# A change to a kernel

A Trainium2 kernel in raw Bass. Each change is traced through the code before it is run; then its result is given, and at the end why.

## The inputs

From the reference program:

~~~python
kernel_name = 'mk_adj_resnorm_d2_adj_r2_d4aa5c'
~~~

The reference program's inputs, by name, type and shape:

~~~text
x: float32 [16, 512, 128]
adj: int32 [16, 512, 512]
L0_gnn_weight: float32 [3, 128, 128]
L0_gnn_w_ih: float32 [384, 128]
L0_gnn_w_hh: float32 [384, 128]
L0_gnn_b_ih: float32 [384]
L0_gnn_b_hh: float32 [384]
L1_gnn_W: float32 [128, 128]
L1_gnn_a: float32 [256, 1]
~~~

## The kernel

This version passes the check below. Parts that the changes do not touch are left out, as marked.

~~~python
from contextlib import ExitStack
import concourse.bass as bass
from concourse import mybir
def gnn_gat_kernel(nc, x, adj, weight, w_ih, w_hh, b_ih, b_hh, gat_w, gat_a, out):
    f32, f32r, bf16, i32 = mybir.dt.float32, mybir.dt.float32r, mybir.dt.bfloat16, mybir.dt.int32
    ALU, ACT = mybir.AluOpType, mybir.ActivationFunctionType
    B, N, D = x.shape
    P = 128
    NT = N // P
    LAYERS = weight.shape[0]
    GATES = 3
    RING = 5
    LAG = LAYERS
    BIG = float(2 ** 53)
    ALPHA = 0.2
    EPS = 1e-5
    def is_int(t):
        return not isinstance(t, bass.RuntimeValue)
    def has_layer(t, k):
# ... lines 20 to 25 stand in the diff
        q = LAYERS * t - LAYERS + (LAYERS - 1 - k)
        if is_int(t):
            q += (1 if t == 0 else 0) - (1 if t == B + 1 else 0)
        return q
    def turn(t, k):
        return 2 * t - 2 + k
    def split_count(t, k):
        return 2 * t + (1 - k)
    x_t = x.rearrange("b (s p) d -> b p s d", p=P)
    adj_t = adj.rearrange("b (s p) n -> b p s n", p=P)
    out_t = out.rearrange("b (s p) d -> b p s d", p=P)
    ctx = ExitStack()
    with ctx:
        def sb(name, shape, dt=f32):
            return ctx.enter_context(nc.sbuf_tensor(name, shape, dt))
        def sem(name):
            return ctx.enter_context(nc.semaphore(name))
        ident = sb("ident", [P, P])
        ident_r = sb("ident_r", [P, P], f32r)
        mask_eye = sb("mask_eye", [P, P], bf16)
        w_nat = sb("w_nat", [P, LAYERS, D])
        wih_nat = sb("wih_nat", [P, GATES, D])
        whh_nat = sb("whh_nat", [P, GATES, D])
        rows = sb("rows", [8, P])
        cols = sb("cols", [P, 8])
        w_T = sb("w_T", [P, LAYERS, D])
        wih_T = sb("wih_T", [P, GATES * D])
        gatw = sb("gatw", [P, D])
        gatw_T = sb("gatw_T", [P, D])
        a_wide = sb("a_wide", [P, 2, P])
        whh_hi = sb("whh_hi", [P, GATES * D], f32r)
        whh_lo = sb("whh_lo", [P, GATES * D], f32r)
        wc_hi = sb("wc_hi", [P, LAYERS, GATES * D], f32r)
        wc_lo = sb("wc_lo", [P, LAYERS, GATES * D], f32r)
        wa1_hi = sb("wa1_hi", [P, P], f32r)
        wa1_lo = sb("wa1_lo", [P, P], f32r)
        wa2x4 = sb("wa2x4", [P, D])
# ... lines 63 to 66 left out
        x_nat = sb("x_nat", [P, NT, D])
        x_res = sb("x_res", [P, NT, D])
        adj_in = sb("adj_in", [P, NT, N], i32)
        edge = sb("edge", [P, RING, NT, N], f32r)
        off = sb("off", [P, RING, NT, N], bf16)
        hT = sb("hT", [P, LAYERS + 1, N])
        hT_hi = sb("hT_hi", [P, LAYERS, N], f32r)
        hT_lo = sb("hT_lo", [P, LAYERS, N], f32r)
        h_nat = sb("h_nat", [P, LAYERS, 2, NT * D], f32r)
# ... lines 76 to 85 left out
        y1 = sb("y1", [P, NT, D])
        y2 = sb("y2", [P, NT, D])
# ... lines 88 to 91 left out
        x1 = sb("x1", [P, NT, D])
        x1T_hi = sb("x1T_hi", [P, N], f32r)
        x1T_lo = sb("x1T_lo", [P, N], f32r)
        s2_junk = sb("s2_junk", [P, NT, D])
        s2x4 = sb("s2x4", [P, NT])
        relu4 = sb("relu4", [P, 2, N])
        neg_e = sb("neg_e", [P, 2, N])
        neg_max = sb("neg_max", [P, NT])
        prob = sb("prob", [P, NT, N])
        col_sum = sb("col_sum", [P, NT])
        inv_sum = sb("inv_sum", [P, NT])
        x1_div = sb("x1_div", [P, NT, D])
        yT = sb("yT", [P, N])
        elu_q = sb("elu_q", [P, NT * D])
        elu_e = sb("elu_e", [P, NT * D])
        res = sb("res", [P, NT * D])
        out_nat = sb("out_nat", [P, NT, D])
# ... lines 109 to 114 left out
        p_in = bank("p_in")
        p_turn = bank("p_turn", 2 * N, f32r)
        p_gat = bank("p_gat")
        p_xT = p_turn[:, 0:N].bitcast(f32)
        p_odd = p_turn[:, N:2 * N].bitcast(f32)
        p_score = [p_gat[:, :], p_odd]
# ... lines 121 to 128 left out
        x_in = sem("x_in")
        x_res_in = sem("x_res_in")
        adj_loaded = sem("adj_loaded")
        edge_made = sem("edge_made")
        off_made = sem("off_made")
        x_hi_made = sem("x_hi_made")
        x_lo_made = sem("x_lo_made")
        xT_turned = sem("xT_turned")
        xT_kept = sem("xT_kept")
        xT_hi_made = sem("xT_hi_made")
        xT_lo_made = sem("xT_lo_made")
        agg_done = sem("agg_done")
# ... lines 141 to 144 left out
        r_done = sem("r_done")
# ... lines 146 to 150 left out
        t2_made = sem("t2_made")
        n_tanh = sem("n_tanh")
        d_made = sem("d_made")
        e_made = sem("e_made")
        h_made = sem("h_made")
        h_hi_made = sem("h_hi_made")
        h_lo_made = sem("h_lo_made")
        nat_turned = sem("nat_turned")
        nat_kept = sem("nat_kept")
# ... lines 160 to 171 stand in the diff
        x1T_lo_made = sem("x1T_lo_made")
        s2_made = sem("s2_made")
        score_done = sem("score_done")
        relu_done = sem("relu_done")
        nege_made = sem("nege_made")
        exp_done = sem("exp_done")
        inv_made = sem("inv_made")
        div_made = sem("div_made")
        att_done = sem("att_done")
        yT_kept = sem("yT_kept")
        gat_done = sem("gat_done")
        q_made = sem("q_made")
        elu_exp = sem("elu_exp")
        res_made = sem("res_made")
        out_made = sem("out_made")
# ... lines 187 to 197 stand in the diff
            def load_adj(b):
                sp.dma_start(adj_in[:, :, :], adj_t[b]).then_inc(adj_loaded, 16)
            sp.dma_start(x_nat[:, :, :], x_t[0]).then_inc(x_in, 16)
            load_adj(0)
            loads = [(w_nat[:, :, :], weight.rearrange("l d e -> d l e")),
                     (wih_nat[:, :, :], w_ih.rearrange("(g p) e -> p g e", p=P)),
                     (whh_nat[:, :, :], w_hh.rearrange("(g p) e -> p g e", p=P)),
                     (rows[0:3, :], b_ih.rearrange("(g p) -> g p", p=P)),
                     (rows[3:6, :], b_hh.rearrange("(g p) -> g p", p=P)),
                     (rows[6:8, :], gat_a.rearrange("(g p) o -> g (p o)", p=P)),
                     (gatw[:, :], gat_w)]
            for dst, src in loads:
                sp.dma_start(dst, src).then_inc(const_in, 16)
            def store(b):
                sp.wait_ge(out_made, b + 1)
                sp.dma_start(out_t[b], out_nat[:, :, :]).then_inc(stored, 16)
            def iteration(t):
                if has_layer(t + 1, 0):
                    sp.wait_ge(xT_turned, t + 1)
                    sp.wait_ge(x_lo_made, t + 1)
                    sp.dma_start(x_nat[:, :, :], x_t[t + 1]).then_inc(x_in, 16)
                    sp.wait_ge(edge_made, t + 1)
                    sp.wait_ge(off_made, t + 1)
                    load_adj(t + 1)
                if has_gat(t + 1):
                    if not is_int(t) or t - LAG >= 0:
                        sp.wait_ge(y1_made, t - LAG + 1)
                    sp.dma_start(x_res[:, :, :], x_t[t + 1 - LAG]).then_inc(x_res_in, 16)
                if not is_int(t) or t - LAG >= 1:
                    store(t - LAG - 1)
            for t in range(LAG + 1):
                iteration(t)
            with sp.Fori(LAG + 1, B - 1) as t:
                iteration(t)
            for t in range(B - 1, B + LAG):
                iteration(t)
            store(B - 1)
            sp.wait_ge(stored, 16 * B)
        @block.gpsimd
        def _(pool):
            nc.gpsimd.memset(ident[:, :], 0.0).then_inc(made_ident, 1)
            nc.gpsimd.memset(mask_eye[:, :], 0.0).then_inc(made_ident, 1)
            pool.wait_ge(made_ident, 2)
            for m, v in ((ident, 1.0), (mask_eye, -BIG)):
                nc.gpsimd.affine_select(out=m[:, :], in_=m[:, :], compare_op=ALU.not_equal, fill=v, base=0,
                                        pattern=[[-1, P]], channel_multiplier=1).then_inc(made_ident, 1)
            nc.gpsimd.memset(minus_half[:, :], -0.5).then_inc(made_ident, 1)
            nc.gpsimd.memset(eps[:, :], EPS).then_inc(made_ident, 1)
# ... lines 246 to 262 stand in the diff
                nc.tensor.matmul(dst, w_lo, r_hi, start=start, stop=False)
                nc.tensor.matmul(dst, w_hi, r_lo, start=False, stop=False)
                return nc.tensor.matmul(dst, w_hi, r_hi, start=False, stop=stop)
            pe.wait_ge(made_ident, 5)
            pe.wait_ge(const_in, 16 * 7)
            for k in range(LAYERS):
                nc.tensor.transpose(p_agg[:, k * P:(k + 1) * P], w_nat[:, k, :], ident[:, :])
            nc.tensor.transpose(p_agg[:, 3 * P:4 * P], gatw[:, :], ident[:, :]).then_inc(const_turned, 1)
            for g in range(GATES):
                nc.tensor.transpose(p_hn[:, g * P:(g + 1) * P], wih_nat[:, g, :], ident[:, :])
            nc.tensor.transpose(p_hn[:, 3 * P:3 * P + 8], rows[:, :], ident[0:8, 0:8]).then_inc(const_turned, 1)
            for g in range(GATES):
                last = nc.tensor.transpose(p_r[:, g * P:(g + 1) * P], whh_nat[:, g, :], ident[:, :])
            last.then_inc(const_turned, 1)
            pe.wait_ge(const_kept, 6)
            for k, dst in enumerate((p_z, p_in, p_gat)):
                nc.tensor.matmul(dst[:, 0:GATES * D], w_T[:, k, :], wih_T[:, :], start=True, stop=True)\
                    .then_inc(const_mul, 1)
            nc.tensor.matmul(p_xT[:, 0:P], gatw_T[:, :], a_wide[:, 0, :], start=True, stop=True)\
                .then_inc(const_mul, 1)
            nc.tensor.matmul(p_odd[:, 0:D], a_wide[:, 1, :], gatw_T[:, :], start=True, stop=True)\
# ... lines 284 to 299 stand in the diff
                        last = nc.tensor.matmul(p_agg[:, :], h_nat[:, k, part, s * D:(s + 1) * D],
                                                edge[:, b % RING, s, :],
                                                start=(s == 0 and part == 1), stop=(s == NT - 1 and part == 0))
                last.then_inc(agg_done, 1)
                if k == 0:
                    pe.wait_ge(xT_hi_made, b + 1)
                    pe.wait_ge(xT_lo_made, b + 1)
# ... lines 307 to 330 stand in the diff
                src = t - 1 if k == 0 else t
                pe.wait_ge(h_hi_made, split_count(src, k))
                pe.wait_ge(h_lo_made, split_count(src, k))
                if k == 0:
                    if not is_int(t) or t >= 2:
                        pe.wait_ge(nat_kept, turn(t - 1, 1) + 1)
                    else:
                        pe.wait_ge(xT_lo_made, t)
                else:
                    if has_layer(t, 0):
                        pe.wait_ge(xT_lo_made, t + 1)
                    pe.wait_ge(nat_kept, turn(t, 0) + 1)
                    if has_gat(t):
                        pe.wait_ge(nege_made, NT * (t - LAG) + NT)
                for part, src_T in ((0, hT_hi), (1, hT_lo)):
                    for s in range(NT):
# ... lines 347 to 352 stand in the diff
                    pe.wait_ge(h_made, slot(t - 1, 2) + 1)
                    if not is_int(t) or b > 0:
                        pe.wait_ge(yT_kept, b)
                    for s in range(NT):
                        last = nc.tensor.transpose(p_gat[:, s * P:(s + 1) * P], hT[:, LAYERS, s * P:(s + 1) * P],
# ... lines 358 to 365 stand in the diff
                    for s in range(NT):
# ... lines 367 to 373 stand in the diff
                        pe.wait_ge(nat_kept, turn(t, 0) + 1)
                    for s in range(NT):
# ... lines 376 to 406 stand in the diff
                    for s in range(NT):
                        last = nc.tensor.matmul(p_in[:, s * D:(s + 1) * D], yT[:, s * P:(s + 1) * P], gatw[:, :],
                                                start=True, stop=True)
                    last.then_inc(gat_done, 1)
            run(pe, iteration)
        @block.scalar
        def _(act):
            act.wait_ge(const_turned, 1)
            nc.scalar.activation(w_T[:, :, :], p_agg[:, 0:3 * P].rearrange("p (l d) -> p l d", l=LAYERS),
                                 ACT.Identity).then_inc(const_kept, 1)
            nc.scalar.activation(gatw_T[:, :], p_agg[:, 3 * P:4 * P], ACT.Identity).then_inc(const_kept, 1)
            act.wait_ge(const_turned, 2)
            nc.scalar.activation(wih_T[:, :], p_hn[:, 0:GATES * D], ACT.Identity).then_inc(const_kept, 1)
            nc.scalar.activation(cols[:, :], p_hn[:, 3 * P:3 * P + 8], ACT.Identity).then_inc(const_kept, 1)
            act.wait_ge(const_turned, 3)
            nc.scalar.activation(whh_hi[:, :], p_r[:, 0:GATES * D], ACT.Identity).then_inc(const_hi, 1)
            for k, src in enumerate((p_z, p_in, p_gat)):
                act.wait_ge(const_mul, k + 1)
                nc.scalar.activation(wc_hi[:, k, :], src[:, 0:GATES * D], ACT.Identity).then_inc(const_hi, 1)
            act.wait_ge(const_mul, 4)
            nc.scalar.activation(wa1_hi[:, :], p_xT[:, 0:P], ACT.Identity).then_inc(const_hi, 1)
            act.wait_ge(const_mul, 5)
            nc.scalar.activation(wa2x4[:, :], p_odd[:, 0:D], ACT.Identity, scale=4.0).then_inc(const_hi, 1)
            act.wait_ge(made_const, 3)
            act.wait_ge(const_kept, 6)
# ... lines 432 to 510 stand in the diff
            dve.wait_ge(made_ident, 5)
            nc.vector.tensor_copy(ident_r[:, :], ident[:, :]).then_inc(made_const, 1)
            dve.wait_ge(const_kept, 4)
            for g in range(2):
                nc.vector.tensor_copy(a_wide[:, g, :], cols[:, 6 + g:7 + g].broadcast_to([P, P]))\
                    .then_inc(const_kept, 1)
            nc.vector.tensor_tensor(t1[:, 0:2], cols[:, 0:2], cols[:, 3:5], ALU.add).then_inc(made_const, 1)
            nc.vector.tensor_scalar(half_b[:, 2:3], cols[:, 5:6], 0.5, None, ALU.mult)
            dve.wait_ge(made_const, 2)
            nc.vector.tensor_scalar(half_b[:, 0:2], t1[:, 0:2], 0.5, None, ALU.mult).then_inc(made_const, 1)
            dve.wait_ge(const_hi, 1)
            nc.vector.tensor_tensor(whh_lo[:, :], p_r[:, 0:GATES * D], whh_hi[:, :].bitcast(f32), ALU.subtract)\
                .then_inc(const_lo, 1)
            for k, src in enumerate((p_z, p_in, p_gat)):
                dve.wait_ge(const_hi, k + 2)
                nc.vector.tensor_tensor(wc_lo[:, k, :], src[:, 0:GATES * D], wc_hi[:, k, :].bitcast(f32),
                                        ALU.subtract).then_inc(const_lo, 1)
            dve.wait_ge(const_hi, 5)
            nc.vector.tensor_tensor(wa1_lo[:, :], p_xT[:, 0:P], wa1_hi[:, :].bitcast(f32), ALU.subtract)\
                .then_inc(const_lo, 1)
            dve.wait_ge(const_hi, 6)
            def agg_part(t, k):
                q = slot(t, k)
# ... lines 534 to 687 stand in the diff
def kernel(**inputs):
    import numpy as _np
    import concourse.bacc as _bacc
    from concourse import mybir as _mybir
    from concourse.bass_utils import run_bass_kernel_spmd as _run
    nc = _bacc.Bacc("TRN2", target_bir_lowering=False, num_devices=1)
    arrays, args = {}, []
    for name in _INS:
        a = _np.ascontiguousarray(inputs[name])
# ... lines 697 to 703 left out
~~~

## The check

Each version is built for the chip and then run in the instruction-level simulator with its race detector on. The run must end, and the outputs must be finite and agree with the reference within bounds. A version can fail by a data race, a semaphore race, a deadlock, NaN or inf, wrong values, a read of memory that it has not written, or a refusal by the build. The simulator fills memory that was never written with NaN and refuses most reads of bytes that still belong to an earlier tile.

## Change 1, to the kernel above

~~~diff
--- before.py
+++ after.py
@@ -20,6 +20,8 @@
         return not is_int(t) or 0 <= t - k < B
     def has_gat(t):
         return not is_int(t) or 0 <= t - LAG < B
+    def had_gat(t):
+        return not is_int(t) or has_gat(t - 1)
     def has_nat(t, k):
         return not is_int(t) or 1 <= t <= B
     def slot(t, k):
@@ -160,12 +162,10 @@
         h3_turned = sem("h3_turned")
         y1_made = sem("y1_made")
         y2_made = sem("y2_made")
-        stats_made = sem("stats_made")
-        var1_made = sem("var1_made")
-        var2_made = sem("var2_made")
-        eps_added = sem("eps_added")
-        rstd1_made = sem("rstd1_made")
-        rstd2_made = sem("rstd2_made")
+        stats_made = [sem(f"stats_made{n}") for n in range(2)]
+        var_made = [sem(f"var_made{n}") for n in range(2)]
+        eps_added = [sem(f"eps_added{n}") for n in range(2)]
+        rstd_made = [sem(f"rstd_made{n}") for n in range(2)]
         x1_made = sem("x1_made")
         x1T_turned = sem("x1T_turned")
         x1T_hi_made = sem("x1T_hi_made")
@@ -187,11 +187,11 @@
         stored = sem("stored")
         block = ctx.enter_context(nc.Block())
         def run(eng, iteration):
-            for t in range(LAG):
+            for t in range(LAG + 1):
                 iteration(t)
-            with eng.Fori(LAG, B) as t:
+            with eng.Fori(LAG + 1, B) as t:
                 iteration(t)
-            for t in range(B, B + LAG):
+            for t in range(B, B + LAG + 1):
                 iteration(t)
         @block.sync
         def _(sp):
@@ -246,17 +246,21 @@
             pool.wait_ge(made_ident, 6)
             def root(which, count):
                 nc.gpsimd.tensor_tensor(var_eps[:, which, :], mv[:, which, :, 1], eps[:, :], ALU.add)\
-                    .then_inc(eps_added, 1)
-                pool.wait_ge(eps_added, count)
+                    .then_inc(eps_added[which], 1)
+                pool.wait_ge(eps_added[which], count)
                 return nc.gpsimd.tensor_tensor(rstd[:, which, :], var_eps[:, which, :], minus_half[:, :], ALU.pow)
             def iteration(t):
                 b = t - LAG
-                pool.wait_ge(var1_made, b + 1)
-                root(0, 2 * b + 1).then_inc(rstd1_made, 1)
-                pool.wait_ge(var2_made, b + 1)
-                root(1, 2 * b + 2).then_inc(rstd2_made, 1)
-            with pool.Fori(LAG, B + LAG) as t:
+                if has_gat(t):
+                    pool.wait_ge(var_made[0], b + 1)
+                    root(0, b + 1).then_inc(rstd_made[0], 1)
+                if had_gat(t):
+                    pool.wait_ge(var_made[1], b)
+                    root(1, b).then_inc(rstd_made[1], 1)
+            iteration(LAG)
+            with pool.Fori(LAG + 1, B + LAG) as t:
                 iteration(t)
+            iteration(B + LAG)
         @block.tensor
         def _(pe):
             def split_product(dst, w_hi, w_lo, r_hi, r_lo, start, stop):
@@ -284,16 +288,16 @@
                 .then_inc(const_mul, 1)
             pe.wait_ge(const_hi, 6)
             pe.wait_ge(const_lo, 5)
-            def layer(t, k):
+            def layer(t, k, between=None):
                 q, b = slot(t, k), t - k
-                first = is_int(t) and q == 0
+                later = not (is_int(t) and q == 0)
                 if k == 0:
                     pe.wait_ge(x_hi_made, b + 1)
                     pe.wait_ge(x_lo_made, b + 1)
                     pe.wait_ge(edge_made, b + 1)
                 else:
                     pe.wait_ge(nat_kept, turn(t if k == 1 else t - 1, k - 1) + 1)
-                if not first:
+                if later:
                     pe.wait_ge(agg_lo_made, q)
                 for s in range(NT):
                     for part in (1, 0):
@@ -307,24 +311,26 @@
                 h = (hT_hi[:, k, :], hT_lo[:, k, :])
                 def w(hi, lo, g):
                     return hi[:, g * D:(g + 1) * D], lo[:, g * D:(g + 1) * D]
-                if not first:
+                if later:
                     pe.wait_ge(hn_kept, q)
                 split_product(p_hn[:, :], *w(whh_hi, whh_lo, 2), *h, True, True).then_inc(hn_done, 1)
-                if not first:
+                if later:
                     pe.wait_ge(r_tanh, q)
                 split_product(p_r[:, :], *w(whh_hi, whh_lo, 0), *h, True, False)
-                if not first:
+                if later:
                     pe.wait_ge(z_tanh, q)
                 split_product(p_z[:, :], *w(whh_hi, whh_lo, 1), *h, True, False)
+                if between:
+                    between()
                 pe.wait_ge(agg_hi_made, q + 1)
                 pe.wait_ge(agg_lo_made, q + 1)
                 a = (agg_hi[:, :], agg_lo[:, :])
                 wc = (wc_hi[:, k, :], wc_lo[:, k, :])
                 split_product(p_r[:, :], *w(*wc, 0), *a, False, True).then_inc(r_done, 1)
-                if not first:
+                if later:
                     pe.wait_ge(t2_made, q)
-                if k == LAYERS - 1 and (not is_int(t) or has_gat(t - 1)):
-                    pe.wait_ge(res_made, t - 1 - LAG + 1)
+                if k == LAYERS - 1 and had_gat(t):
+                    pe.wait_ge(res_made, t - LAG)
                 split_product(p_in[:, :], *w(*wc, 2), *a, True, True).then_inc(in_done, 1)
                 split_product(p_z[:, :], *w(*wc, 1), *a, False, True).then_inc(z_done, 1)
             def to_nat(t, k):
@@ -347,6 +353,23 @@
                         last = nc.tensor.transpose(p_turn[:, part * N + s * P:part * N + (s + 1) * P],
                                                    src_T[:, k + 1, s * P:(s + 1) * P], ident_r[:, :])
                 last.then_inc(nat_turned, 1)
+            def scores(t, tiles):
+                b = t - LAG
+                if tiles[0] == 0:
+                    pe.wait_ge(x1T_hi_made, b + 1)
+                    pe.wait_ge(x1T_lo_made, b + 1)
+                    if has_nat(t, 0):
+                        pe.wait_ge(nat_kept, turn(t, 0) + 1)
+                for j in tiles:
+                    if j >= 2:
+                        pe.wait_ge(nege_made, NT * b + j - 1)
+                    dst = p_score[j % 2]
+                    split_product(dst, wa1_hi[:, :], wa1_lo[:, :], x1T_hi[:, :], x1T_lo[:, :], True, False)
+                    for s in range(NT):
+                        last = nc.tensor.matmul(dst[:, s * P:(s + 1) * P],
+                                                off[:, b % RING, s, j * P:(j + 1) * P], mask_eye[:, :],
+                                                start=False, stop=(s == NT - 1))
+                    last.then_inc(score_done, 1)
             def iteration(t):
                 b = t - LAG
                 if has_gat(t):
@@ -358,8 +381,8 @@
                                                    ident[:, :])
                     last.then_inc(h3_turned, 1)
                 if has_layer(t, 2):
-                    layer(t, 2)
-                if has_nat(t, 0):
+                    layer(t, 2, lambda: to_nat(t, 0))
+                elif has_nat(t, 0):
                     to_nat(t, 0)
                 if has_gat(t):
                     pe.wait_ge(x1_made, b + 1)
@@ -367,7 +390,9 @@
                         last = nc.tensor.transpose(p_gat[:, s * P:(s + 1) * P], x1[:, s, :], ident[:, :])
                     last.then_inc(x1T_turned, 1)
                 if has_layer(t, 1):
-                    layer(t, 1)
+                    layer(t, 1, (lambda: scores(t, (0, 1))) if has_gat(t) else None)
+                elif has_gat(t):
+                    scores(t, (0, 1))
                 if has_layer(t, 0):
                     pe.wait_ge(x_in, 16 * (t + 1))
                     if has_nat(t, 0):
@@ -376,31 +401,19 @@
                         last = nc.tensor.transpose(p_xT[:, s * P:(s + 1) * P], x_nat[:, s, :], ident[:, :])
                     last.then_inc(xT_turned, 1)
                 if has_gat(t):
-                    pe.wait_ge(x1T_hi_made, b + 1)
-                    pe.wait_ge(x1T_lo_made, b + 1)
-                    pe.wait_ge(nat_kept, turn(t, 0) + 1) if has_nat(t, 0) else None
-                    for j in range(NT):
-                        if j >= 2:
-                            pe.wait_ge(nege_made, NT * b + j - 1)
-                        dst = p_score[j % 2]
-                        split_product(dst, wa1_hi[:, :], wa1_lo[:, :], x1T_hi[:, :], x1T_lo[:, :], True, False)
-                        for s in range(NT):
-                            last = nc.tensor.matmul(dst[:, s * P:(s + 1) * P],
-                                                    off[:, b % RING, s, j * P:(j + 1) * P], mask_eye[:, :],
-                                                    start=False, stop=(s == NT - 1))
-                        last.then_inc(score_done, 1)
+                    scores(t, (2, 3))
                 if has_layer(t, 0):
                     layer(t, 0)
-                if has_nat(t, 1):
-                    to_nat(t, 1)
                 if has_gat(t):
                     pe.wait_ge(div_made, b + 1)
                     pe.wait_ge(exp_done, NT * b + NT)
-                    pe.wait_ge(nege_made, NT * b + NT)
                     for j in range(NT):
                         last = nc.tensor.matmul(p_gat[:, :], x1_div[:, j, :], prob[:, j, :],
                                                 start=(j == 0), stop=(j == NT - 1))
                     last.then_inc(att_done, 1)
+                if has_nat(t, 1):
+                    to_nat(t, 1)
+                if has_gat(t):
                     pe.wait_ge(yT_kept, b + 1)
                     if has_layer(t, 0):
                         pe.wait_ge(t2_made, slot(t, 0) + 1)
@@ -432,79 +445,122 @@
             def agg_part(t, k):
                 act.wait_ge(agg_done, slot(t, k) + 1)
                 nc.scalar.activation(agg_hi[:, :], p_agg[:, :], ACT.Identity).then_inc(agg_hi_made, 1)
-            def gates(t, k):
-                q = slot(t, k)
-                later = not (is_int(t) and q == 0)
+            def gate_hn(t, k):
+                q = slot(t, k)
                 act.wait_ge(hn_done, q + 1)
-                if later:
+                if not (is_int(t) and q == 0):
                     act.wait_ge(t1_made, q)
                 nc.scalar.activation(hn[:, :], p_hn[:, :], ACT.Identity, bias=half_b[:, 2:3], scale=0.5)\
                     .then_inc(hn_kept, 1)
-                act.wait_ge(r_done, q + 1)
+            def gate_r(t, k):
+                act.wait_ge(r_done, slot(t, k) + 1)
                 nc.scalar.activation(tr[:, :], p_r[:, :], ACT.Tanh, bias=half_b[:, 0:1], scale=0.5)\
                     .then_inc(r_tanh, 1)
+            def gate_z(t, k):
+                q = slot(t, k)
                 act.wait_ge(z_done, q + 1)
-                if later:
+                if not (is_int(t) and q == 0):
                     act.wait_ge(e_made, q)
                 nc.scalar.activation(tz[:, :], p_z[:, :], ACT.Tanh, bias=half_b[:, 1:2], scale=0.5)\
                     .then_inc(z_tanh, 1)
+            def gate_n(t, k):
+                q = slot(t, k)
                 act.wait_ge(t2_made, q + 1)
-                if later:
+                if not (is_int(t) and q == 0):
                     act.wait_ge(h_made, q)
                 nc.scalar.activation(nn[:, :], t2[:, :], ACT.Tanh, bias=cols[:, 2:3]).then_inc(n_tanh, 1)
+            def split_h(t, k):
+                act.wait_ge(h_made, slot(t, k) + 1)
+                nc.scalar.activation(hT_hi[:, k + 1, :], hT[:, k + 1, :], ACT.Identity).then_inc(h_hi_made, 1)
             def keep_nat(t, k):
                 act.wait_ge(nat_turned, turn(t, k) + 1)
-                nc.scalar.activation(h_nat[:, k + 1, :, :], p_turn[:, :].bitcast(f32).rearrange("p (h n) -> p h n", h=2), ACT.Identity)\
+                nc.scalar.activation(h_nat[:, k + 1, :, :],
+                                     p_turn[:, :].bitcast(f32).rearrange("p (h n) -> p h n", h=2), ACT.Identity)\
                     .then_inc(nat_kept, 1)
-            def iteration(t):
-                b = t - LAG
-                if has_layer(t, 2):
-                    agg_part(t, 2)
-                    gates(t, 2)
-                if has_nat(t, 0):
-                    keep_nat(t, 0)
-                if has_gat(t):
-                    act.wait_ge(x1T_turned, b + 1)
-                    nc.scalar.activation(x1T_hi[:, :], p_gat[:, :], ACT.Identity).then_inc(x1T_hi_made, 1)
-                if has_layer(t, 1):
-                    agg_part(t, 1)
-                    gates(t, 1)
-                if has_layer(t, 0):
-                    act.wait_ge(xT_turned, t + 1)
-                    if not is_int(t) or t >= 1:
-                        act.wait_ge(d_made, slot(t - 1, 0) + 1)
-                    nc.scalar.activation(hT[:, 0, :], p_xT, ACT.Identity).then_inc(xT_kept, 1)
-                    nc.scalar.activation(hT_hi[:, 0, :], p_xT, ACT.Identity).then_inc(xT_hi_made, 1)
-                if has_gat(t):
-                    act.wait_ge(s2_made, b + 1)
-                    for j in range(NT):
-                        act.wait_ge(score_done, NT * b + j + 1)
-                        if j >= 2:
-                            act.wait_ge(nege_made, NT * b + j - 1)
-                        nc.scalar.activation(relu4[:, j % 2, :], p_score[j % 2], ACT.Relu,
-                                             bias=s2x4[:, j:j + 1], scale=4.0).then_inc(relu_done, 1)
-                        if j >= 1:
-                            exp_tile(b, j - 1)
-                    exp_tile(b, NT - 1)
-                if has_layer(t, 0):
-                    agg_part(t, 0)
-                    gates(t, 0)
-                if has_nat(t, 1):
-                    keep_nat(t, 1)
-                if has_gat(t):
-                    act.wait_ge(att_done, b + 1)
-                    nc.scalar.activation(yT[:, :], p_gat[:, :], ACT.Identity).then_inc(yT_kept, 1)
-                    elu(t)
+            def relu_tile(b, j):
+                act.wait_ge(score_done, NT * b + j + 1)
+                if j >= 2:
+                    act.wait_ge(nege_made, NT * b + j - 1)
+                nc.scalar.activation(relu4[:, j % 2, :], p_score[j % 2], ACT.Relu,
+                                     bias=s2x4[:, j:j + 1], scale=4.0).then_inc(relu_done, 1)
             def exp_tile(b, j):
                 act.wait_ge(nege_made, NT * b + j + 1)
                 nc.scalar.activation(prob[:, j, :], neg_e[:, j % 2, :], ACT.Exp, bias=neg_max[:, j:j + 1],
                                      scale=-1.0, accum_out=col_sum[:, j:j + 1]).then_inc(exp_done, 1)
-            def elu(t):
-                b = t - LAG
+            def elu(b):
                 act.wait_ge(gat_done, b + 1)
                 nc.scalar.activation(elu_q[:, :], p_in[:, :], ACT.Relu, scale=-1.0).then_inc(q_made, 1)
                 act.wait_ge(q_made, b + 1)
                 nc.scalar.activation(elu_e[:, :], elu_q[:, :], ACT.Exp, scale=-1.0).then_inc(elu_exp, 1)
+            def iteration(t):
+                b = t - LAG
+                if had_gat(t):
+                    elu(b - 1)
+                if has_layer(t, 2):
+                    agg_part(t, 2)
+                    gate_hn(t, 2)
+                    gate_r(t, 2)
+                if has_nat(t, 0):
+                    keep_nat(t, 0)
+                if has_layer(t, 2):
+                    gate_z(t, 2)
+                if has_gat(t):
+                    act.wait_ge(x1T_turned, b + 1)
+                    nc.scalar.activation(x1T_hi[:, :], p_gat[:, :], ACT.Identity).then_inc(x1T_hi_made, 1)
+                if has_layer(t, 2):
+                    gate_n(t, 2)
+                if has_layer(t, 1):
+                    agg_part(t, 1)
+                    gate_hn(t, 1)
+                if has_layer(t, 0):
+                    act.wait_ge(x_in, 16 * (t + 1))
+                    if not is_int(t) or t >= 1:
+                        act.wait_ge(agg_done, slot(t - 1, 0) + 1)
+                    nc.scalar.activation(h_nat[:, 0, 0, :].rearrange("p (s d) -> p s d", s=NT), x_nat[:, :, :],
+                                         ACT.Identity).then_inc(x_hi_made, 1)
+                if has_gat(t):
+                    act.wait_ge(s2_made, b + 1)
+                    relu_tile(b, 0)
+                    relu_tile(b, 1)
+                if has_layer(t, 1):
+                    gate_r(t, 1)
+                if has_gat(t):
+                    exp_tile(b, 0)
+                if has_layer(t, 1):
+                    gate_z(t, 1)
+                if has_gat(t):
+                    exp_tile(b, 1)
+                if has_layer(t, 1):
+                    gate_n(t, 1)
+                if has_layer(t, 0):
+                    act.wait_ge(xT_turned, t + 1)
+                    if not is_int(t) or t >= 1:
+                        act.wait_ge(d_made, slot(t - 1, 0) + 1)
+                    nc.scalar.activation(hT_hi[:, 0, :], p_xT, ACT.Identity).then_inc(xT_hi_made, 1)
+                if has_gat(t):
+                    relu_tile(b, 2)
+                if has_layer(t, 0):
+                    act.wait_ge(xT_lo_made, t + 1)
+                    nc.scalar.activation(hT[:, 0, :], p_xT, ACT.Identity).then_inc(xT_kept, 1)
+                if has_gat(t):
+                    relu_tile(b, 3)
+                    exp_tile(b, 2)
+                if has_layer(t, 1):
+                    split_h(t, 1)
+                if has_gat(t):
+                    exp_tile(b, 3)
+                if has_layer(t, 0):
+                    agg_part(t, 0)
+                    gate_hn(t, 0)
+                    gate_r(t, 0)
+                    gate_z(t, 0)
+                    gate_n(t, 0)
+                    split_h(t, 0)
+                if has_gat(t):
+                    act.wait_ge(att_done, b + 1)
+                    nc.scalar.activation(yT[:, :], p_gat[:, :], ACT.Identity).then_inc(yT_kept, 1)
+                if has_nat(t, 1):
+                    keep_nat(t, 1)
             run(act, iteration)
         @block.vector
         def _(dve):
@@ -534,154 +590,177 @@
                 dve.wait_ge(agg_hi_made, q + 1)
                 nc.vector.tensor_tensor(agg_lo[:, :], p_agg[:, :], agg_hi[:, :].bitcast(f32), ALU.subtract)\
                     .then_inc(agg_lo_made, 1)
-            def n_gate(t, k):
+            def make_t1(t, k):
                 q = slot(t, k)
                 dve.wait_ge(hn_kept, q + 1)
                 dve.wait_ge(r_tanh, q + 1)
                 nc.vector.scalar_tensor_tensor(t1[:, :], tr[:, :], 1.0, hn[:, :], ALU.add, ALU.mult)\
                     .then_inc(t1_made, 1)
+            def make_t2(t, k):
+                q = slot(t, k)
                 dve.wait_ge(t1_made, q + 1)
                 dve.wait_ge(in_done, q + 1)
                 if not (is_int(t) and q == 0):
                     dve.wait_ge(n_tanh, q)
                 nc.vector.tensor_tensor(t2[:, :], p_in[:, :], t1[:, :], ALU.add).then_inc(t2_made, 1)
-            def finish(t, k):
+            def make_d(t, k):
                 q = slot(t, k)
                 dve.wait_ge(n_tanh, q + 1)
                 if k == 0:
                     dve.wait_ge(xT_kept, t + 1)
                 nc.vector.tensor_tensor(dd[:, :], hT[:, k, :], nn[:, :], ALU.subtract).then_inc(d_made, 1)
+            def make_e(t, k):
+                q = slot(t, k)
                 dve.wait_ge(d_made, q + 1)
                 dve.wait_ge(z_tanh, q + 1)
                 nc.vector.scalar_tensor_tensor(ee[:, :], tz[:, :], 1.0, dd[:, :], ALU.add, ALU.mult)\
                     .then_inc(e_made, 1)
+            def make_h(t, k):
+                q = slot(t, k)
                 dve.wait_ge(e_made, q + 1)
                 nc.vector.scalar_tensor_tensor(hT[:, k + 1, :], ee[:, :], 0.5, nn[:, :], ALU.mult, ALU.add)\
                     .then_inc(h_made, 1)
-                if k < LAYERS - 1:
-                    dve.wait_ge(h_made, q + 1)
-                    nc.vector.tensor_copy(hT_hi[:, k + 1, :], hT[:, k + 1, :]).then_inc(h_hi_made, 1)
-                    dve.wait_ge(h_hi_made, split_count(t, k))
-                    nc.vector.tensor_tensor(hT_lo[:, k + 1, :], hT[:, k + 1, :], hT_hi[:, k + 1, :].bitcast(f32),
-                                            ALU.subtract).then_inc(h_lo_made, 1)
+            def split_h(t, k):
+                dve.wait_ge(h_hi_made, split_count(t, k))
+                nc.vector.tensor_tensor(hT_lo[:, k + 1, :], hT[:, k + 1, :], hT_hi[:, k + 1, :].bitcast(f32),
+                                        ALU.subtract).then_inc(h_lo_made, 1)
             def after_wait(n):
                 nc.vector.memset(tick[:, n:n + 1], 0.0)
-            def moments(which, src, count, done):
+            def node_stats(which, src):
                 for s in range(NT):
                     last = nc.vector.bn_stats(stats[:, which, s, :], src[:, s, :])
-                last.then_inc(stats_made, 1)
-                dve.wait_ge(stats_made, count)
+                last.then_inc(stats_made[which], 1)
+            def moments(which, b):
+                dve.wait_ge(stats_made[which], b + 1)
                 after_wait(which)
                 for s in range(NT):
                     last = nc.vector.bn_aggr(mv[:, which, s, :], stats[:, which, s, :])
-                last.then_inc(done, 1)
+                last.then_inc(var_made[which], 1)
             def normalize(which, dst, src):
                 for s in range(NT):
                     last = nc.vector.tensor_scalar(dst[:, s, :], src[:, s, :], mv[:, which, s, 0:1],
                                                    rstd[:, which, s:s + 1], ALU.subtract, ALU.mult)
                 return last
-            def elu_res(t):
-                b = t - LAG
-                dve.wait_ge(q_made, b + 1)
-                nc.vector.scalar_tensor_tensor(res[:, :], p_in[:, :], 0.0, x1[:, :, :].rearrange("p s d -> p (s d)"),
-                                               ALU.max, ALU.add).then_inc(res_made, 1)
-            def norm2(t):
-                b = t - LAG
-                dve.wait_ge(elu_exp, b + 1)
-                dve.wait_ge(res_made, b + 1)
-                nc.vector.scalar_tensor_tensor(y2[:, :, :].rearrange("p s d -> p (s d)"), elu_e[:, :], -1.0, res[:, :],
-                                               ALU.add, ALU.add).then_inc(y2_made, 1)
-                dve.wait_ge(y2_made, b + 1)
-                moments(1, y2, 2 * b + 2, var2_made)
-            def finish2(t):
-                b = t - LAG
-                dve.wait_ge(rstd2_made, b + 1)
-                if not is_int(b) or b >= 1:
-                    dve.wait_ge(stored, 16 * b)
-                normalize(1, out_nat, y2).then_inc(out_made, 1)
+            def neg_e_tile(b, j):
+                dve.wait_ge(relu_done, NT * b + j + 1)
+                if j >= 2:
+                    dve.wait_ge(exp_done, NT * b + j - 1)
+                after_wait(2 + j)
+                nc.vector.tensor_tensor_reduce(neg_e[:, j % 2, :], p_score[j % 2], relu4[:, j % 2, :],
+                                               -ALPHA, 3e38, ALU.add, ALU.min, neg_max[:, j:j + 1])\
+                    .then_inc(nege_made, 1)
             def iteration(t):
                 b = t - LAG
-                if has_layer(t, 0):
-                    dve.wait_ge(adj_loaded, 16 * (t + 1))
-                    nc.vector.tensor_scalar(edge[:, t % RING, :, :], adj_in[:, :, :], 0.0, None, ALU.not_equal)\
-                        .then_inc(edge_made, 1)
                 if has_gat(t):
                     dve.wait_ge(h3_turned, b + 1)
                     dve.wait_ge(x_res_in, 16 * (b + 1))
                     nc.vector.tensor_tensor(y1[:, :, :], p_gat[:, :].rearrange("p (s d) -> p s d", s=NT),
                                             x_res[:, :, :], ALU.add).then_inc(y1_made, 1)
+                if had_gat(t):
+                    dve.wait_ge(q_made, b)
+                    nc.vector.scalar_tensor_tensor(res[:, :], p_in[:, :], 0.0,
+                                                   x1[:, :, :].rearrange("p s d -> p (s d)"),
+                                                   ALU.max, ALU.add).then_inc(res_made, 1)
+                if has_gat(t):
+                    dve.wait_ge(y1_made, b + 1)
+                    node_stats(0, y1)
                 if has_layer(t, 2):
                     agg_part(t, 2)
                 if has_gat(t):
-                    dve.wait_ge(y1_made, b + 1)
-                    moments(0, y1, 2 * b + 1, var1_made)
-                if has_layer(t, 0):
-                    nc.vector.tensor_scalar(off[:, t % RING, :, :], adj_in[:, :, :], 0.0, None, ALU.is_le)\
-                        .then_inc(off_made, 1)
-                if has_gat(t):
-                    dve.wait_ge(rstd1_made, b + 1)
+                    moments(0, b)
+                if has_layer(t, 0):
+                    dve.wait_ge(adj_loaded, 16 * (t + 1))
+                    nc.vector.tensor_scalar(edge[:, t % RING, :, :], adj_in[:, :, :], 0.0, None, ALU.not_equal)\
+                        .then_inc(edge_made, 1)
+                if has_gat(t):
+                    dve.wait_ge(rstd_made[0], b + 1)
+                    if had_gat(t):
+                        dve.wait_ge(res_made, b)
                     normalize(0, x1, y1).then_inc(x1_made, 1)
                 if has_layer(t, 2):
-                    n_gate(t, 2)
-                if has_layer(t, 0):
-                    dve.wait_ge(x_in, 16 * (t + 1))
-                    if not is_int(t) or t >= 1:
-                        dve.wait_ge(agg_done, slot(t - 1, 0) + 1)
-                    nc.vector.tensor_copy(h_nat[:, 0, 0, :].rearrange("p (s d) -> p s d", s=NT),
-                                          x_nat[:, :, :]).then_inc(x_hi_made, 1)
-                    dve.wait_ge(x_hi_made, t + 1)
-                    nc.vector.tensor_tensor(h_nat[:, 0, 1, :].rearrange("p (s d) -> p s d", s=NT),
-                                            x_nat[:, :, :],
-                                            h_nat[:, 0, 0, :].bitcast(f32).rearrange("p (s d) -> p s d", s=NT),
-                                            ALU.subtract).then_inc(x_lo_made, 1)
-                if has_gat(t):
-                    dve.wait_ge(x1T_hi_made, b + 1)
-                    nc.vector.tensor_tensor(x1T_lo[:, :], p_gat[:, :], x1T_hi[:, :].bitcast(f32), ALU.subtract)\
-                        .then_inc(x1T_lo_made, 1)
-                if has_layer(t, 2):
-                    finish(t, 2)
-                if has_layer(t, 1):
-                    agg_part(t, 1)
+                    make_t1(t, 2)
+                if had_gat(t):
+                    dve.wait_ge(elu_exp, b)
+                    nc.vector.scalar_tensor_tensor(y2[:, :, :].rearrange("p s d -> p (s d)"), elu_e[:, :], -1.0,
+                                                   res[:, :], ALU.add, ALU.add).then_inc(y2_made, 1)
+                if has_layer(t, 2):
+                    make_t2(t, 2)
                 if has_gat(t):
                     dve.wait_ge(x1_made, b + 1)
                     for s in range(NT):
                         last = nc.vector.tensor_tensor_reduce(s2_junk[:, s, :], x1[:, s, :], wa2x4[:, :], 1.0, 0.0,
                                                               ALU.mult, ALU.add, s2x4[:, s:s + 1])
                     last.then_inc(s2_made, 1)
-                if has_layer(t, 1):
-                    n_gate(t, 1)
+                if had_gat(t):
+                    dve.wait_ge(y2_made, b)
+                    node_stats(1, y2)
+                if has_gat(t):
+                    dve.wait_ge(x1T_hi_made, b + 1)
+                    nc.vector.tensor_tensor(x1T_lo[:, :], p_gat[:, :], x1T_hi[:, :].bitcast(f32), ALU.subtract)\
+                        .then_inc(x1T_lo_made, 1)
+                if has_layer(t, 2):
+                    make_d(t, 2)
+                if has_layer(t, 1):
+                    agg_part(t, 1)
+                if has_layer(t, 2):
+                    make_e(t, 2)
+                if had_gat(t):
+                    moments(1, b - 1)
+                if has_layer(t, 2):
+                    make_h(t, 2)
+                if has_layer(t, 0):
+                    dve.wait_ge(x_hi_made, t + 1)
+                    nc.vector.tensor_tensor(h_nat[:, 0, 1, :].rearrange("p (s d) -> p s d", s=NT), x_nat[:, :, :],
+                                            h_nat[:, 0, 0, :].bitcast(f32).rearrange("p (s d) -> p s d", s=NT),
+                                            ALU.subtract).then_inc(x_lo_made, 1)
+                if has_gat(t):
+                    neg_e_tile(b, 0)
+                if has_layer(t, 1):
+                    make_t1(t, 1)
+                if has_gat(t):
+                    neg_e_tile(b, 1)
+                if has_layer(t, 1):
+                    make_t2(t, 1)
+                if had_gat(t):
+                    dve.wait_ge(rstd_made[1], b)
+                    if not is_int(b) or b >= 2:
+                        dve.wait_ge(stored, 16 * (b - 1))
+                    normalize(1, out_nat, y2).then_inc(out_made, 1)
                 if has_layer(t, 0):
                     dve.wait_ge(xT_hi_made, t + 1)
                     nc.vector.tensor_tensor(hT_lo[:, 0, :], p_xT, hT_hi[:, 0, :].bitcast(f32), ALU.subtract)\
                         .then_inc(xT_lo_made, 1)
                 if has_layer(t, 1):
-                    finish(t, 1)
-                if has_gat(t):
-                    for j in range(NT):
-                        dve.wait_ge(relu_done, NT * b + j + 1)
-                        if j >= 2:
-                            dve.wait_ge(exp_done, NT * b + j - 1)
-                        after_wait(2 + j)
-                        nc.vector.tensor_tensor_reduce(neg_e[:, j % 2, :], p_score[j % 2], relu4[:, j % 2, :],
-                                                       -ALPHA, 3e38, ALU.add, ALU.min, neg_max[:, j:j + 1])\
-                            .then_inc(nege_made, 1)
+                    make_d(t, 1)
+                if has_gat(t):
+                    neg_e_tile(b, 2)
+                if has_layer(t, 1):
+                    make_e(t, 1)
+                if has_gat(t):
+                    neg_e_tile(b, 3)
+                if has_layer(t, 1):
+                    make_h(t, 1)
+                if has_layer(t, 0):
+                    nc.vector.tensor_scalar(off[:, t % RING, :, :], adj_in[:, :, :], 0.0, None, ALU.is_le)\
+                        .then_inc(off_made, 1)
+                if has_layer(t, 1):
+                    split_h(t, 1)
                 if has_layer(t, 0):
                     agg_part(t, 0)
                 if has_gat(t):
                     dve.wait_ge(exp_done, NT * b + NT)
                     nc.vector.reciprocal(inv_sum[:, :], col_sum[:, :]).then_inc(inv_made, 1)
                     dve.wait_ge(inv_made, b + 1)
-                    for s in range(NT):
-                        last = nc.vector.tensor_scalar(x1_div[:, s, :], x1[:, s, :], inv_sum[:, s:s + 1], None,
-                                                       ALU.mult)
-                    last.then_inc(div_made, 1)
-                if has_layer(t, 0):
-                    n_gate(t, 0)
-                    finish(t, 0)
-                if has_gat(t):
-                    elu_res(t)
-                    norm2(t)
-                    finish2(t)
+                    nc.vector.tensor_tensor(x1_div[:, :, :], x1[:, :, :],
+                                            inv_sum[:, :].rearrange("p (s o) -> p s o", o=1).broadcast_to([P, NT, D]),
+                                            ALU.mult).then_inc(div_made, 1)
+                if has_layer(t, 0):
+                    make_t1(t, 0)
+                    make_t2(t, 0)
+                    make_d(t, 0)
+                    make_e(t, 0)
+                    make_h(t, 0)
+                    split_h(t, 0)
             run(dve, iteration)
 _INS = ["x", "adj", "L0_gnn_weight", "L0_gnn_w_ih", "L0_gnn_w_hh", "L0_gnn_b_ih", "L0_gnn_b_hh", "L1_gnn_W",
         "L1_gnn_a"]
~~~

### Trace

1. Hunks in diff order.
 - `had_gat(t)` is added, true for a register `t` or when `has_gat(t - 1)`.
 - The norm semaphores become four two-element lists.
 - `run` peels `LAG + 1` trips in front, loops from `LAG + 1` to `B`, and adds a tail trip `t = B + LAG`.
 - Pool: root 1 handles the previous graph, with peeled first and last trips.
 - PE `layer`: a `between` callback, and `res_made` with `t - LAG`.
 - PE: `scores` is factored out. `to_nat(t, 0)` and `scores(t, (0, 1))` become callbacks. Attention moves ahead of `to_nat(t, 1)`.
 - ACT: gates are split up, x_hi and the `hT_hi` split move here, `hT[:, 0]` is copied after `xT_lo_made`, and `elu` moves to the next trip.
 - DVE: the work is split up and reordered, and `x1_div` becomes one broadcast multiply.

2. Constants. The three sources `(p_z, p_in, p_gat)` are indexed against `w_T[:, k, :]`, and layers 0, 1 and 2 are called, so LAYERS = 3 and LAG = 3. NT is 4 and D is 128. `slot` gives 0 for (0,0), 1 for (1,1), 2 for (1,0), 3 for (2,2), and 3B-1 for (B+1,2). This makes 3B consecutive slots, unchanged.

3. Norm semaphores. Pool at t=3 has `has_gat` true and `had_gat(3)` false, so root 0 uses count 1. At t=4, root 0 uses 2 and root 1 waits `var_made[1]` ≥ 1. At t=B+3 only root 1 runs, with count B. DVE calls `moments(1, b - 1)` at t, so its `stats_made[1]` target is b and the B increments match. Each name has one incrementing engine. The counts balance.

4. Is `out_nat` overwritten before it is stored? DVE at t produces graph b-1 and waits `stored` ≥ 16(b-1) once b ≥ 2. Sync issues `store(b - 2)` in its trip t-1, after `out_made` ≥ b-1. The wait covers the DMA and can be met.

5. Does the late `elu` leave `p_in` or `x1` exposed? PE layer 2 waits `res_made` ≥ t-LAG = b before writing `p_in`, and `res` follows `q_made`. `normalize(0, x1, ...)` waits `res_made` ≥ b. At t=B+2 no layer runs, but the PE has waited `x1_made`, which follows that same `res_made`. Both buffers are ordered.

6. `p_xT` is now read last by ACT's `hT[:, 0, :]` copy, after `xT_lo_made`, so a PE wait on `xT_lo_made` alone no longer covers that read. `to_nat(t, 1)` also waits `h_hi_made` ≥ 2t, which comes from `split_h(t, 1)`, issued later on ACT. The Trainium skill's PSUM page describes the ScalarE queue as strict FIFO. For `to_nat(1, 0)`, `h_hi_made` ≥ 1 follows `h_made`, then `d_made`, then `xT_kept`. The read is covered in both places.

7. Scores. j=0 writes `p_gat` after both x1T split waits. j=1 writes `p_odd` after `nat_kept` ≥ turn(t,0)+1. j=2 and j=3 wait `nege_made` at 4b+1 and 4b+2. The removed wait `nege_made` ≥ 4b+4 before attention is implied by `exp_done` ≥ 4b+4, since `exp_tile` waits `nege_made` for its tile. At t=B+1, `p_odd` was last read by `keep_nat(B, 1)`, and layer 2 waits `nat_kept` ≥ turn(B,1)+1.

8. A middle trip t (4 ≤ t < B), checked for a cycle.
 - PE layer 2 reaches `to_nat(t, 0)`, which needs `h_hi_made` and `h_lo_made` ≥ 2t-1, made in trip t-1.
 - Of this trip's PE work, ACT needs only `agg_done` and `hn_done`, issued before the callback, ahead of its `gate_r` wait.
 - Layer 1's callback needs `x1T_lo_made`, which DVE makes before `agg_part(t, 1)`.
 - ACT's `relu_tile(b, 0)` comes before `gate_r(t, 1)` and needs the scores, which the PE issues before `r_done`.
 - DVE's `x_lo` follows ACT's x_hi, which needs `x_in` from sync trip t-1.

 The middle trip completes.

9. x_hi and the `hT_hi` split on ACT. `h_nat[:, 0, 0]` is rewritten after `agg_done` ≥ slot(t-1,0)+1, and x_lo inherits that order through `x_hi_made`. Sync's reload of `x_nat` waits `x_lo_made` and `xT_turned`. `inv_sum` viewed as [P, 4, 1] and broadcast to [P, 4, 128] matches `x1`, with both inputs in SBUF.

10. Boundary trips of the first callback. The old code had `layer(t, 2)` followed by a separate `if has_nat(t, 0):`. The new code is `layer(t, 2, lambda: to_nat(t, 0))` with `elif has_nat(t, 0)`. When layer 2 exists, is `has_nat` always true? `has_layer(t, 2)` holds for 2 ≤ t ≤ B+1, and `has_nat` for 1 ≤ t ≤ B. They differ at t=1, which the elif handles, and at t=B+1. There layer 2 runs and `if between: between()` calls `to_nat(B + 1, 0)`. The second callback, by contrast, carries its `has_gat(t)` condition.

11. Does `to_nat` guard itself? Its body runs without a gap from `def to_nat(t, k):` (old line 330) to `src = t - 1 if k == 0 else t` (old line 331), with no `has_nat` test. At t=B+1, k=0, src = B, so the first wait is `pe.wait_ge(h_hi_made, split_count(B, 0))`, which is 2B+1.

12. How far does `h_hi_made` rise? ACT's `split_h(t, 1)` runs for t=1..B, giving B. `split_h(t, 0)` runs for t=0..B-1, giving B more. The total is 2B, because ACT's copy is guarded by `has_layer(t, 0)`. `h_lo_made` on DVE also ends at 2B. No other printed line increments either one.

13. Consequence. The PE stops inside layer (B+1,2) before its `r_done`. ACT waits in `gate_r(B + 1, 2)`, DVE in `make_t1(B + 1, 2)`, and sync for an `out_made` that never comes. Trip B+1 is always emitted by `range(B, B + LAG + 1)`, so this does not depend on timing.

14. Weighing. The slots, norm counts and bank handovers examined are ordered up to trip B, with no race or bad value seen. The certain fault is the unguarded transpose callback at t=B+1, waiting for 2B+1 on a semaphore that ends at 2B. The forecast is a hang in the first drain trips.

Verdict before the run: it deadlocks (chance of passing: 3 in 100).

### Result

The version deadlocked.

~~~text
DeadlockException: Deadlock detected!
simulate(): machine quiescent with 10 timeline(s) still parked — deadlock:
  The program has branches, so an instruction said to be still to come may never run.
  Core 0: PE is stuck at I-1266 (EventSemaphore, just before kernel.py:353): h_hi_made (Sem135) is 32 and must be >= 33. Everything found on this core that adds to it has run; ACT I-1780 (Activation, kernel.py:474) is the last in program order.
  Core 0: PL is stuck at I-178 (TensorTensor, kernel.py:248): var_made1 (Sem145) is 13 and must be >= 14. DVE I-2449 (BNStatsAggregate, kernel.py:637) would add 1, but comes 24 instructions after I-2420, where DVE is stuck; 2 more instructions would add to it.
  Core 0: DVE is stuck at I-2420 (TensorScalarPtr, kernel.py:597): r_tanh (Sem127) is 47 and must be >= 48. ACT I-1797 (Activation, kernel.py:457) would add 1, but ACT is stuck at it.
  Core 0: ACT is stuck at I-1797 (Activation, kernel.py:457): r_done (Sem124) is 47 and must be >= 48. PE I-1279 (Matmult, kernel.py:269) would add 1, but comes 12 instructions after I-1266, where PE is stuck.
  Core 0: SP is stuck at I-140 (DMACopy, kernel.py:213): out_made (Sem167) is 13 and must be >
~~~

## Trying a fix

Steps 10 to 12 found this fault. With B = 16, the PE's wait for `h_hi_made` at 33 is `split_count(B, 0)` in `to_nat(B + 1, 0)`, and 32 is the final 2B. The callback needs the `has_nat(t, 0)` guard. The `scores` callback already has its own.

~~~diff
--- before.py
+++ after.py
@@ -382,5 +382,5 @@
                     last.then_inc(h3_turned, 1)
                 if has_layer(t, 2):
-                    layer(t, 2, lambda: to_nat(t, 0))
+                    layer(t, 2, (lambda: to_nat(t, 0)) if has_nat(t, 0) else None)
                 elif has_nat(t, 0):
                     to_nat(t, 0)
~~~

At t = B+1 the callback becomes None, so the PE goes on to `r_done`; trips 2 to B, register trips included, keep the transposes inside layer 2. No count moves, since ACT's `keep_nat` already has the same guard. The remaining risk is a race or a wrong wait in trips B+1 to B+3, which the hang cut short. The `res_made`, `var_made` and `stored` targets there recount correctly, so a pass is likely. Chance of passing: 90 in 100.

The patched version failed with a data race.

~~~text
RaceCondition: Single-core race (core 0)
READ(res) without proper synchronization with prior op WRITE(res) which is DVE instruction #1213, but this READ is only synchronized with DVE instructions through #1212.
Prior Instruction I-2532 : DVE TensorScalarPtr wait:S[q_made]>=16 out=[dt.float32@res_set:[[512, 128], [1, 512]]] in=[dt.float32@p_in_set:[[512, 128], [1, 512]], 0, dt.float32@x1_set:[[512, 128], [1, 512]]] op0=AluOpType.max reverse0=False op1=AluOpType.add reverse1=False apply_transpose=False is_tensor_scalar_addr=False is_scalar_tensor_tensor=True is_tensor_tensor_scan=False negate_second_output=False  update:S[res_made]++1
[cut]
~~~

### A second try, on top of the first

The hang is gone, and a race that it hid now shows. The message is cut after the prior op, the DVE write of `res` that waits `q_made` at 16. With B = 16 that is trip B+3. The reader of `res` is the `y2` sum; it is synchronized with DVE only through #1212, and the write is #1213. The old `norm2` waited `res_made`; the change dropped that wait and left one only before `normalize(0, x1, y1)`, under `has_gat(t)`. Trips up to B+2 pass that line before the sum. At B+3 `has_gat` is false, and the sum waits `elu_exp` alone, which follows ACT work, not this DVE write. The sum needs `res_made` at b in every `had_gat` trip, so the wait belongs directly before it. DVE's other reads of what it wrote in the last trip have `y2_made`, `stats_made` and `rstd_made` waits.

~~~diff
--- before.py
+++ after.py
@@ -682,4 +682,5 @@
                 if had_gat(t):
                     dve.wait_ge(elu_exp, b)
+                    dve.wait_ge(res_made, b)
                     nc.vector.scalar_tensor_tensor(y2[:, :, :].rearrange("p s d -> p (s d)"), elu_e[:, :], -1.0,
                                                    res[:, :], ALU.add, ALU.add).then_inc(y2_made, 1)
~~~

At t = B+3, `res_made` reaches b = B only through the write just issued, so the sum is ordered behind it. In earlier trips the wait repeats one already passed. It cannot hang, because the increment comes earlier in DVE order and `q_made` comes from `elu(b - 1)`. The remaining risk is another dependency in the tail behind this race. The later waits there recount well, so a pass is likely. Chance of passing: 90 in 100.

The patched version passed the check.

The run confirms that the build, the race detector and the values are clean with both lines in; the patched version was not run on a chip. The two edits together cure both faults. The new wait adds order in trip B+3 alone. The cause's "left one only" holds for DVE; PE's layer 2 waits `res_made` too. The forecast's "targets there recount correctly" missed an absent wait, not a wrong target.

## Why change 1 failed

The deciding rule comes from the code and the first message: a wait above a semaphore's final count never ends. Before the change, the separate `if has_nat(t, 0):` kept `to_nat` out of the drain trip in which layer 2 still runs. The Trainium skill's page on debugging hangs lists unsatisfiable semaphore waits as a usual cause, so a chip would hang too (not run).

The second fault has its own rule, which the race message bears out: a DVE read of what DVE has just written needs a wait or an explicit drain that orders it after that write, a wait being on the write's own semaphore or on one raised only after the write has completed, in every trip. The Trainium skill's VectorE page says that the DRAIN that follows every Vector instruction by itself does not make such a read safe. Before the change, `norm2` held that wait itself, whatever the other blocks did.

The trace in hindsight. The forecast was right. Steps 10 to 12 decided it, and step 13's chain matches the PE, ACT and DVE lines of the first message.

Step 5 ordered `p_in` and `x1` but did not ask about DVE's own read of `res`. Step 14's "no race or bad value seen" was limited to trips up to B, and the race lay in the last trip, behind the hang. The first message bears out step 8, since PE had passed every middle trip when it stopped in trip 17. The pass of the patched version agrees with the orders closed in steps 4 to 7 and 9.

To carry over. When a guarded call is moved into a callback of another guarded call, compare the two trip ranges at both ends, and compare the callback's wait target with the semaphore's final count. When an instruction relies on a wait inside a differently guarded block, check the drain trip where that block is skipped.
